# A change to a kernel

A Trainium2 kernel in Tile for eight cores. Each change is traced through the code before it is run; then its result is given, and at the end why.

## The inputs

From the reference program:

~~~python
kernel_name = 'mk_metaformer_d1_conv_nchw384_0df0a3'
~~~

The reference program's inputs, by name, type and shape, before any split over the cores:

~~~text
x: bfloat16 [8, 384, 32, 32]
L0_conv_qkv_w: bfloat16 [384, 1152]
L0_conv_qkv_b: bfloat16 [1152]
L0_conv_proj_w: bfloat16 [384, 384]
L0_conv_proj_b: bfloat16 [384]
L0_conv_mlp_w1: bfloat16 [2, 192]
L0_conv_mlp_b1: bfloat16 [192]
L0_conv_mlp_w2: bfloat16 [192, 8]
L0_conv_mlp_b2: bfloat16 [8]
L0_ffn_W1: bfloat16 [1536, 384]
L0_ffn_b1: bfloat16 [1536]
L0_ffn_W2: bfloat16 [384, 1536]
L0_ffn_b2: bfloat16 [384]
~~~

## The kernel

This version passes the check below.

~~~python
from contextlib import ExitStack
import ml_dtypes
import numpy as np
import concourse.bass as bass
from concourse import mybir
from concourse.libnrt import PhysicalAddress, get_dma_mask_from_physical, logical_to_physical_core_id
F = mybir.dt.float32
B = mybir.dt.bfloat16
ACT = mybir.ActivationFunctionType
ALU = mybir.AluOpType
AX = mybir.AxisListType
ET = mybir.EngineType
LIM = 127.99999
SHIFT = 60.0
SC = 48.0 ** -0.5
def input_shard_spec():
    return {"x": (("core_a", "core_b", "hbm"), None, None, None)}
def fl(ap):
    return ap.rearrange("p a b -> p (a b)")
def _consts():
    u, cc = np.meshgrid(31.0 - np.arange(63), 31.0 - np.arange(64), indexing="ij")
    rel = np.stack([u.reshape(-1), cc.reshape(-1), np.full(4032, 31.0)]).astype(ml_dtypes.bfloat16)
    return rel
def _group_masks():
    p, m = np.arange(128)[:, None], np.arange(12)[None]
    row = m * 128 + p
    m1 = -np.stack([(row // 307 == g) / (307.0 * 384.0) for g in range(5)], 1)
    m2 = -np.stack([(row[:, :3] // 76 == g) / (76.0 * 1536.0) for g in range(5)], 1)
    return np.concatenate([m1.reshape(128, 60), m2.reshape(128, 15)], 1).astype(np.float32)
def kernel(tc, ins, outs):
    nc = tc.nc
    x = ins["x"]
    qkv_w, qkv_b = ins["L0_conv_qkv_w"], ins["L0_conv_qkv_b"]
    proj_w, proj_b = ins["L0_conv_proj_w"], ins["L0_conv_proj_b"]
    mw1, mb1, mw2 = ins["L0_conv_mlp_w1"], ins["L0_conv_mlp_b1"], ins["L0_conv_mlp_w2"]
    W1, b1, W2, b2 = ins["L0_ffn_W1"], ins["L0_ffn_b1"], ins["L0_ffn_W2"], ins["L0_ffn_b2"]
    egrid = nc.dram_tensor("egrid", [8, 4032], B)
    bgrid = nc.dram_tensor("bgrid", [8, 4032], F)
    reld = nc.inline_tensor(_consts(), "reltab")
    idd = nc.inline_tensor(np.eye(128, dtype=np.float32), "ident")
    idbd = nc.inline_tensor(np.eye(128).astype(ml_dtypes.bfloat16), "identb")
    gmd = nc.inline_tensor(_group_masks(), "gmasks")
    pid = nc.sync.partition_id()
    with tc.sbuf_pool(name="c", bufs=1) as c, tc.sbuf_pool(name="w", bufs=2) as w, \
            tc.psum_pool(name="s", bufs=3) as psS, tc.psum_pool(name="pv", bufs=1) as psV, \
            tc.psum_pool(name="mi", bufs=1) as psM, ExitStack() as st:
        early = st.enter_context(ExitStack())
        ep = early.enter_context(tc.sbuf_pool(name="early", bufs=1))
        ms = st.enter_context(tc.manual_schedule(
            engines={ET.PE, ET.Activation, ET.DVE, ET.Pool, ET.SP}))
        ones = c.tile([128, 128], B, name="ones")
        nc.vector.memset(ones[:], 1.0)
        warm = c.tile([128, 512], B, name="warm")
        nc.vector.memset(warm[:], 1.0)
        rel = ep.tile([128, 4032], B, name="rel")
        w1s = c.tile([128, 192], B, name="w1s")
        for g in range(2):
            nc.sync.dma_start(out=w1s[32 * g:32 * g + 2], in_=mw1[:, :])
            nc.sync.dma_start(out=w1s[32 * g + 2:32 * g + 3], in_=mb1[:].unsqueeze(0))
            nc.gpsimd.dma_start(out=rel[32 * g:32 * g + 3], in_=reld[:, :])
        xt = c.tile([128, 3, 1024], B, name="xt")
        xv = x[0].rearrange("(k p) h w -> p k (h w)", p=128)
        for n in range(2):
            nc.scalar.dma_start(out=xt[:, :, n * 512:(n + 1) * 512], in_=xv[:, :, n * 512:(n + 1) * 512])
        nc.scalar.preload_act_table_set("gelu_and_others")
        idb = c.tile([128, 128], B, name="idb")
        nc.sync.dma_start(out=idb[:], in_=idbd[:, :])
        w2b = c.tile([128, 3, 8], B, name="w2b")
        nc.vector.memset(w2b[:], 0.0)
        wraw = c.tile([128, 3, 1152], B, name="wraw")
        nc.sync.dma_start(out=wraw[:], in_=qkv_w[:, :].rearrange("(k p) n -> p k n", p=128))
        nc.sync.dma_start(out=w2b[:, 0], in_=mw2[0:128, :])
        nc.sync.dma_start(out=w2b[0:64, 1], in_=mw2[128:192, :])
        nc.sync.dma_start(out=w2b[64:128, 2], in_=mw2[128:192, :])
        bqb = c.tile([128, 8], B, name="bqb")
        nc.vector.memset(bqb[:], 0.0)
        for hh in range(2):
            nc.sync.dma_start(
                out=bqb[hh * 64:hh * 64 + 48, 0:4],
                in_=qkv_b[0:384].rearrange("(j e d) -> e d j", e=2, d=48)[hh])
        idf = c.tile([128, 128], F, name="idf")
        nc.sync.dma_start(out=idf[:], in_=idd[:, :])
        w1t = c.tile([128, 3, 1536], B, name="w1t")
        nc.sync.dma_start_transpose(out=w1t[:], in_=W1[:, :])
        w2t = c.tile([128, 12, 384], B, name="w2t")
        nc.sync.dma_start_transpose(out=w2t[:], in_=W2[:, :])
        for hh in range(2):
            nc.sync.dma_start(
                out=bqb[hh * 64:hh * 64 + 48, 4:8],
                in_=qkv_b[768:1152].rearrange("(j e d) -> e d j", e=2, d=48)[hh])
        small = c.tile([128, 18], B, name="small")
        nc.sync.dma_start(out=small[:, 0:3], in_=proj_b[:].rearrange("(k p) -> p k", p=128))
        nc.sync.dma_start(out=small[:, 3:6], in_=b2[:].rearrange("(k p) -> p k", p=128))
        nc.sync.dma_start(out=small[:, 6:18], in_=b1[:].rearrange("(k p) -> p k", p=128))
        gmk = c.tile([128, 75], F, name="gmk")
        nc.sync.dma_start(out=gmk[:], in_=gmd[:, :])
        b2r = c.tile([128, 384], B, name="b2r")
        b1r = c.tile([128, 128], B, name="b1r")
        onesf = c.tile([128, 128], F, name="onesf")
        nc.vector.memset(onesf[:], 1.0)
        mhalf = c.tile([128, 4], F, name="mhalf")
        nc.vector.memset(mhalf[:], -0.5)
        w2f = c.tile([128, 3, 32], F, name="w2f")
        nc.vector.memset(w2f[:], 0.0)
        qT = [c.tile([128, 1024], B, name=f"qT{j}") for j in range(4)]
        kT = [c.tile([128, 1024], B, name=f"kT{j}") for j in range(4)]
        vs = [c.tile([128, 8, 2, 64], B, name=f"vs{j}") for j in range(4)]
        wqk = [c.tile([128, 3, 2, 2, 64], B, name=f"wqk{j}") for j in range(4)]
        for j in range(4):
            nc.vector.memset(wqk[j][:, :, :, :, 48:64], 0.0)
            nc.vector.memset(vs[j][:, :, :, 48:64], 1.0)
        wp = c.tile([128, 4, 384], B, name="wp")
        nc.gpsimd.memset(wp[:], 0.0)
        xn = c.tile([128, 3, 1024], B, name="xn", tag="xn")
        hidA = ep.tile([128, 4, 1008], F, name="hidA")
        hidB = ep.tile([128, 2, 1008], F, name="hidB")
        def warmup(ap, n):
            for _ in range(n):
                nc.tensor.matmul(ap, lhsT=ones[:], rhs=warm[:], start=True, stop=True)
        def relmm(i, pre):
            ps = psS.tile([128, 2, 512], F, name="ps", tag="s")
            warmup(ps[:, 0], pre)
            for e in range(1 if i < 4 else 2):
                for m in range(2):
                    g = slice(32 * m, 32 * m + 3)
                    if i < 4:
                        o = i * 1008 + m * 504
                        nc.tensor.matmul(ps[:, m, 0:504], lhsT=w1s[g, 0:128], rhs=rel[g, o:o + 504],
                                         start=True, stop=True)
                    else:
                        o = (2 * e + i - 4) * 1008 + m * 504
                        nc.tensor.matmul(ps[64 * e:64 * e + 64, m, 0:504], lhsT=w1s[g, 128:192],
                                         rhs=rel[g, o:o + 504], start=True, stop=True, skip_group_check=True)
            dst = hidA[:, i] if i < 4 else hidB[:, i - 4]
            nc.scalar.activation(dst.rearrange("p (m f) -> p m f", m=2), ps[:, :, 0:504], ACT.Gelu, scale=1.0 / 31.0)
        gp = []
        def gridmm(kc):
            for m in range(2):
                for q in range(4):
                    hid = hidA[:, q] if kc == 0 else hidB[:, q % 2]
                    nc.tensor.matmul(gp[m][32 * q:32 * q + 32, 0:504], lhsT=w2f[:, 0 if kc == 0 else 1 + q // 2],
                                     rhs=hid[:, m * 504:m * 504 + 504],
                                     start=(kc == 0), stop=(kc == 1), skip_group_check=True)
        def ln_sq(src, n):
            sq = w.tile([128, 3, 512], B, name="sq", tag="sq")
            sl = slice(n * 512, (n + 1) * 512)
            nc.vector.tensor_tensor(sq[:], src[:, :, sl], src[:, :, sl], op=ALU.mult)
            return sq
        def ln_sum(src, n, sq, pool, tag):
            ps = pool.tile([128, 512], F, name="lns", tag=tag)
            for i in range(4):
                for k in range(3):
                    o = n * 512 + i * 128
                    nc.tensor.matmul(ps[:, i:i + 1], lhsT=src[:, k, o:o + 128], rhs=ones[:, 0:1],
                                     start=(k == 0), stop=(k == 2), skip_group_check=True)
            for i in range(4):
                for k in range(3):
                    nc.tensor.matmul(ps[:, 4 + i:5 + i], lhsT=sq[:, k, i * 128:(i + 1) * 128], rhs=ones[:, 0:1],
                                     start=(k == 0), stop=(k == 2), skip_group_check=True)
            return ps
        def ln_small(ps, eps):
            s8 = w.tile([128, 8], F, name="s8", tag="s8")
            nc.vector.tensor_scalar(s8[:], ps[:, 0:8], 1.0 / 384.0, None, op0=ALU.mult)
            hl = w.tile([128, 12], B, name="hl", tag="hl")
            m2 = w.tile([128, 4], F, name="m2", tag="m2")
            nc.vector.tensor_tensor(m2[:], s8[:, 0:4], s8[:, 0:4], op=ALU.mult)
            var = w.tile([128, 4], F, name="var", tag="var")
            nc.vector.tensor_tensor(var[:], s8[:, 4:8], m2[:], op=ALU.subtract)
            nc.vector.tensor_scalar(var[:], var[:], 0.0, eps, op0=ALU.max, op1=ALU.add)
            nc.gpsimd.tensor_tensor(hl[:, 8:12], var[:], mhalf[:], op=ALU.pow)
            nc.vector.tensor_copy(hl[:, 0:4], s8[:, 0:4])
            nc.vector.tensor_tensor(hl[:, 4:8], s8[:, 0:4], hl[:, 0:4], op=ALU.subtract)
            return hl
        def bcol(ap):
            return ap.broadcast_to([128, 128])
        def ln_bm(hl, mb):
            for i in range(4):
                o = mb[:, i * 128:(i + 1) * 128]
                nc.tensor.matmul(o, lhsT=bcol(hl[:, i:i + 1]), rhs=idb[:], start=True, stop=False, skip_group_check=True)
                nc.tensor.matmul(o, lhsT=bcol(hl[:, 4 + i:5 + i]), rhs=idb[:], start=False, stop=True, skip_group_check=True)
        def ln_br(hl, rb):
            for i in range(4):
                nc.tensor.matmul(rb[:, i * 128:(i + 1) * 128], lhsT=bcol(hl[:, 8 + i:9 + i]), rhs=idb[:],
                                 start=True, stop=True, skip_group_check=True)
        def ln_d(src, n, mb):
            d = w.tile([128, 3, 512], B, name="d", tag="d")
            nc.vector.tensor_tensor(d[:], src[:, :, n * 512:(n + 1) * 512], mb.unsqueeze(1).broadcast_to([128, 3, 512]),
                                    op=ALU.subtract)
            return d
        def ln_r(rb, act):
            rs = w.tile([128, 512], B, name="rs", tag="rs")
            if act:
                nc.scalar.activation(rs[:], rb, ACT.Copy)
            else:
                nc.vector.tensor_copy(rs[:], rb)
            return rs
        def ln_m(dst, n, d, rs):
            nc.vector.tensor_tensor(dst[:, :, n * 512:(n + 1) * 512], d[:], rs[:].unsqueeze(1).broadcast_to([128, 3, 512]),
                                    op=ALU.mult)
        def wpad(j):
            for t in range(2):
                nc.gpsimd.tensor_copy(wqk[j][:, :, t, :, 0:48],
                                      wraw[:, :, t * 384 + j * 96:t * 384 + j * 96 + 96].rearrange("p k (e d) -> p k e d", e=2))
        def rev(n):
            hi = 1023 - n * 512
            lo = hi - 512
            return slice(hi, lo if lo >= 0 else None, -1)
        def qk_mm(j, t, n, ps):
            for k in range(3):
                nc.tensor.matmul(ps, lhsT=fl(wqk[j][:, k, t]), rhs=xn[:, k, n * 512:(n + 1) * 512],
                                 start=(k == 0), stop=(k == 2))
        wps = psM.tile([128, 512], F, name="wps", tag="mi")
        warmup(wps[:], 8)
        bqf = c.tile([128, 4], F, name="bqf")
        sq0 = ln_sq(xt, 0)
        sq1 = ln_sq(xt, 1)
        relmm(0, 0)
        relmm(1, 2)
        relmm(2, 2)
        st0 = ln_sum(xt, 0, sq0, psM, "mi")
        hl0 = ln_small(st0, 1e-6)
        relmm(3, 2)
        st1 = ln_sum(xt, 1, sq1, psV, "pv")
        hl1 = ln_small(st1, 1e-6)
        nc.vector.tensor_copy(w2f[:, :, 0:8], w2b[:])
        nc.vector.tensor_copy(bqf[:], bqb[:, 0:4])
        mb0 = psS.tile([128, 2, 512], F, name="mb0", tag="s")
        warmup(mb0[:, 0], 2)
        ln_bm(hl0, mb0[:, 0])
        br0 = psM.tile([128, 512], F, name="br0", tag="mi")
        ln_br(hl0, br0[:])
        d0 = ln_d(xt, 0, mb0[:, 0])
        rs0 = ln_r(br0[:], True)
        ln_m(xn, 0, d0, rs0)
        relmm(4, 2)
        relmm(5, 2)
        wpad(0)
        gp.append(psV.tile([128, 512], F, name="gp0", tag="pv"))
        gp.append(psM.tile([128, 512], F, name="gp1", tag="mi"))
        gridmm(0)
        mb1 = psS.tile([128, 2, 512], F, name="mb1", tag="s")
        ln_bm(hl1, mb1[:, 0])
        br1 = psS.tile([128, 512], F, name="br1", tag="s")
        ln_br(hl1, br1[:])
        d1 = ln_d(xt, 1, mb1[:, 0])
        rs1 = ln_r(br1[:], True)
        nc.scalar.preload_act_table_set("natural_log_exp_and_others")
        gridmm(1)
        kq0 = psS.tile([128, 2, 512], F, name="kq0", tag="s")
        warmup(kq0[:, 0], 1)
        qk_mm(0, 1, 0, kq0[:, 0])
        gm = c.tile([128, 2], F, name="gm")
        for m in range(2):
            nc.vector.tensor_reduce(gm[:, m:m + 1], gp[m][:, 0:504], AX.X, ALU.max)
        nc.vector.tensor_tensor(gm[:, 0:1], gm[:, 0:1], gm[:, 1:2], op=ALU.max)
        ln_m(xn, 1, d1, rs1)
        tp = psS.tile([128, 2, 512], F, name="tp", tag="s")
        nc.tensor.transpose(tp[0:1, 0, 0:128], gm[:, 0:1], idf[:])
        kq0q = psS.tile([128, 512], F, name="kq0q", tag="s")
        qk_mm(0, 0, 0, kq0q[:])
        nc.scalar.activation(kT[0][:, 0:512], kq0[:, 0], ACT.Copy)
        nc.scalar.activation(qT[0][:, rev(0)], kq0q[:], ACT.Identity, bias=bqf[:, 0:1])
        for j in range(1, 4):
            wpad(j)
        smf = c.tile([128, 18], F, name="smf")
        pbf, b2f, b1f = smf[:, 0:3], smf[:, 3:6], smf[:, 6:18]
        for hh in range(2):
            nc.sync.dma_start(
                out=wp[hh * 64:hh * 64 + 48],
                in_=proj_w[:, :].rearrange("(j e d) n -> e d j n", e=2, d=48)[hh])
        early.close()
        att = st.enter_context(ExitStack())
        ptp = att.enter_context(tc.sbuf_pool(name="pt", bufs=20, reuse_waits="tile"))
        ea = att.enter_context(tc.sbuf_pool(name="ea", bufs=1, reuse_waits="tile"))
        E = [ea.tile([128, 2, 63, 32], B, name=f"E{j}") for j in range(4)]
        gr = c.tile([1, 32], F, name="gr")
        gz = c.tile([128, 1], F, name="gz")
        gr4 = c.tile([1, 4, 32], F, name="gr4")
        nbias = c.tile([128, 1], F, name="nbias")
        eg = c.tile([128, 2, 504], B, name="eg")
        def gmax():
            nc.vector.tensor_reduce(gr[:], tp[0:1, 0, 0:128].rearrange("p (q h) -> p h q", q=4), AX.X, ALU.max)
            nc.vector.tensor_copy(gr4[:], gr[:].unsqueeze(1).broadcast_to([1, 4, 32]))
            nc.tensor.matmul(tp[:, 1, 0:1], lhsT=fl(gr4[:]), rhs=onesf[0:1, 0:1], start=True, stop=True)
            nc.vector.tensor_scalar(nbias[:], tp[:, 1, 0:1], -1.0, SHIFT, op0=ALU.mult, op1=ALU.add)
            nc.vector.tensor_copy(gz[:], gp[1][:, 503:504])
            qk(0)
            qk(1)
        def egrid_exp():
            for m in range(2):
                nc.scalar.activation(eg[:, m], gp[m][:, 0:504], ACT.Exp, bias=nbias[:, 0:1])
            for q in range(4):
                (nc.sync if q % 2 else nc.gpsimd).dma_start(out=egrid[:, q * 1008:(q + 1) * 1008],
                                                            in_=fl(eg[32 * q:32 * q + 8]))
            for lo, hi in ((16, 32), (32, 60), (0, 16)):
                for e in range(2):
                    for a in range(4):
                        (nc.gpsimd if lo == 16 and e else nc.sync).dma_start(
                            out=E[0][32 * a:32 * a + 32, e, lo:hi],
                            in_=bass.AP(tensor=egrid, offset=e * 4032 + (a + lo) * 64,
                                        ap=[[1, 32], [64, hi - lo], [1, 32]]))
            for j in range(1, 4):
                for a in range(4):
                    nc.sync.dma_start(
                        out=E[j][32 * a:32 * a + 32].rearrange("p e r w -> p (e r) w")[:, 0:123],
                        in_=bass.AP(tensor=egrid, offset=2 * j * 4032 + a * 64, ap=[[1, 32], [64, 123], [1, 32]]))
        def kq1():
            ps = psS.tile([128, 2, 512], F, name="kq1", tag="s")
            qk_mm(0, 1, 1, ps[:, 0])
            qk_mm(0, 0, 1, ps[:, 1])
            nc.vector.tensor_copy(kT[0][:, 512:1024], ps[:, 0])
            nc.vector.tensor_scalar(qT[0][:, rev(1)], ps[:, 1], bqf[:, 0:1], None, op0=ALU.add)
        def mi_tile(pv):
            if pv:
                return psV.tile([128, 512], F, name="mip", tag="pv")
            return psM.tile([128, 512], F, name="mim", tag="mi")
        def q_proj(j, n, pv=False):
            ps = mi_tile(pv)
            qk_mm(j, 0, n, ps[:])
            if pv:
                return lambda: nc.scalar.activation(qT[j][:, rev(n)], ps[:], ACT.Identity, bias=bqf[:, j:j + 1])
            return lambda: nc.vector.tensor_scalar(qT[j][:, rev(n)], ps[:], bqf[:, j:j + 1], None, op0=ALU.add)
        def k_proj(j, n, pv=False):
            ps = mi_tile(pv)
            qk_mm(j, 1, n, ps[:])
            if pv:
                return lambda: nc.scalar.activation(kT[j][:, n * 512:(n + 1) * 512], ps[:], ACT.Copy)
            return lambda: nc.vector.tensor_copy(kT[j][:, n * 512:(n + 1) * 512], ps[:])
        vtile = []
        def v_proj(j, n, pv=False):
            ps = mi_tile(pv)
            for i in range(4):
                kt = 4 * n + i
                for k in range(3):
                    nc.tensor.matmul(ps[:, i * 96:(i + 1) * 96], lhsT=xn[:, k, kt * 128:(kt + 1) * 128],
                                     rhs=wraw[:, k, 768 + j * 96:864 + j * 96], start=(k == 0), stop=(k == 2),
                                     skip_group_check=True)
            vtile[:] = [ps]
            return lambda: nc.vector.tensor_copy(vs[j][:, 4 * n:4 * n + 4, :, 0:48],
                                                 ps[:, 0:384].rearrange("p (t e d) -> p t e d", t=4, e=2))
        oT = [c.tile([128, 1024], B, name=f"oT{j}") for j in range(4)]
        def norm_a(j, n, pv):
            lr = w.tile([128, 4, 2], F, name="lr", tag="lr")
            ou = w.tile([128, 512], B, name="ou", tag=f"ou{(2 * j + n) % 2}")
            v = pv[:].rearrange("p (q h d) -> p q h d", q=4, h=2)
            nc.vector.reciprocal(lr[:], v[:, :, :, 48])
            nc.vector.tensor_tensor(ou[:].rearrange("p (q h d) -> p q h d", q=4, h=2), v,
                                    lr[:].unsqueeze(3).broadcast_to([128, 4, 2, 64]), op=ALU.mult)
            return ou
        def norm_d(ou, mi=False, to=None):
            rb = mi_tile(not mi) if to is None else to
            for q in range(4):
                nc.tensor.matmul(rb[:, q * 128:(q + 1) * 128], lhsT=ou[:, q * 128:(q + 1) * 128], rhs=idb[:],
                                 start=True, stop=True, skip_group_check=True)
            return rb
        def norm_e(j, n, rb):
            nc.vector.tensor_copy(oT[j][:, rev(1 - n)], rb[:])
        nq = c.tile([128, 4, 2], F, name="nq")
        nqf = c.tile([128, 2], F, name="nqf")
        chk = c.tile([1, 8], F, name="chk")
        flag = c.tile([1, 1], mybir.dt.int32, name="flag")
        def norms_sq(j, i):
            sq = w.tile([128, 1024], B, name=f"nsq{i}", tag=f"nsq{i}")
            src = (qT, kT)[i][j]
            nc.vector.tensor_tensor(sq[:], src[:], src[:], op=ALU.mult)
            nsq[j, i] = sq
        def norms_mm(j, pv=False):
            ps = mi_tile(pv)
            for i, sq in enumerate([nsq.pop((a, b)) for a in (j, j + 1) for b in range(2)]):
                for b in range(8):
                    o = 16 * i + 2 * b
                    nc.tensor.matmul(ps[:, o:o + 2], lhsT=sq[:, b * 128:(b + 1) * 128], rhs=hsel[:],
                                     start=True, stop=True, skip_group_check=True)
            return lambda: nc.vector.tensor_reduce(
                nq[:, j:j + 2].rearrange("p j i -> p (j i)"), ps[:, 0:64].rearrange("p (i f) -> p i f", i=4), AX.X, ALU.max)
        nsq = {}
        def check_a(pv=False):
            nc.vector.tensor_reduce(nqf[:], nq[:].rearrange("p j i -> p i j"), AX.X, ALU.max)
            ps = mi_tile(pv)
            nc.tensor.transpose(ps[0:1, 0:128], nqf[:, 0:1], idf[:])
            nc.tensor.transpose(ps[0:1, 128:256], nqf[:, 1:2], idf[:])
            nc.tensor.transpose(ps[0:1, 256:384], gz[:], idf[:])
            def ev():
                nc.vector.tensor_reduce(chk[:, 0:2], ps[0:1, 0:256].rearrange("p (i f) -> p i f", i=2), AX.X, ALU.max)
                dd = c.tile([1, 8], F, name="dd")
                nc.vector.tensor_tensor(dd[:], gr[:, 0:8], ps[0:1, 288:296], op=ALU.subtract)
                nc.vector.tensor_reduce(chk[:, 2:3], dd[:], AX.X, ALU.max)
                nc.vector.tensor_scalar(chk[:, 3:4], chk[:, 0:1], chk[:, 1:2], SC * SC, op0=ALU.mult, op1=ALU.mult)
                nc.vector.tensor_scalar(chk[:, 2:3], chk[:, 2:3], -1.0, SHIFT + 71.0, op0=ALU.mult, op1=ALU.add)
                nc.vector.tensor_scalar(chk[:, 2:3], chk[:, 2:3], 0.0, None, op0=ALU.max)
                nc.vector.tensor_tensor(chk[:, 4:5], chk[:, 2:3], chk[:, 2:3], op=ALU.mult)
                nc.vector.tensor_scalar(chk[:, 5:6], chk[:, 3:4], 4.0, chk[:, 4:5], op0=ALU.mult, op1=ALU.subtract)
                nc.vector.tensor_scalar(chk[:, 6:7], chk[:, 3:4], -400.0, chk[:, 5:6], op0=ALU.add, op1=ALU.max)
                nc.vector.tensor_scalar(chk[:, 7:8], chk[:, 6:7], 0.0, None, op0=ALU.is_gt)
                nc.vector.tensor_copy(flag[:], chk[:, 7:8])
            return ev
        def check_load():
            flagv.append(nc.values_load(flag[:], engines=(ET.PE, ET.Activation, ET.DVE, ET.Pool, ET.SP), min_val=0, max_val=1))
        flagv = []
        nm1 = c.tile([128, 5], F, name="nm1")
        nm2 = c.tile([128, 5], F, name="nm2")
        gms = c.tile([128, 75], F, name="gms")
        def bin_sums(pv=False):
            ps = mi_tile(pv)
            for m in range(12):
                for k in range(3):
                    nc.tensor.matmul(ps[:, m:m + 1], lhsT=w1t[:, k, m * 128:(m + 1) * 128], rhs=ones[:, 0:1],
                                     start=(k == 0), stop=(k == 2), skip_group_check=True)
            for m in range(3):
                for k in range(12):
                    nc.tensor.matmul(ps[:, 12 + m:13 + m], lhsT=w2t[:, k, m * 128:(m + 1) * 128], rhs=ones[:, 0:1],
                                     start=(k == 0), stop=(k == 11), skip_group_check=True)
            def ev():
                for o, n in ((0, 12), (12, 3)):
                    v = slice(5 * o, 5 * (o + n))
                    nc.vector.tensor_tensor(gms[:, v].rearrange("p (g m) -> p g m", g=5),
                                            gmk[:, v].rearrange("p (g m) -> p g m", g=5),
                                            ps[:, o:o + n].unsqueeze(1).broadcast_to([128, 5, n]), op=ALU.mult)
            return ev
        def bin_means(pv=False):
            ps = mi_tile(pv)
            nc.tensor.matmul(ps[:, 0:75], lhsT=onesf[:], rhs=gms[:], start=True, stop=True)
            def ev():
                nc.vector.tensor_reduce(nm1[:], ps[:, 0:60].rearrange("p (g m) -> p g m", g=5), AX.X, ALU.add)
                nc.vector.tensor_reduce(nm2[:], ps[:, 60:75].rearrange("p (g m) -> p g m", g=5), AX.X, ALU.add)
            return ev
        def bin_apply(wt, g, gs, nm):
            v = wt[:, :, g * gs:(g + 1) * gs]
            nc.scalar.activation(v, v, ACT.Sign, bias=nm[:, g:g + 1])
        def vbias(pv=False):
            ps = mi_tile(pv)
            for m in range(3):
                for j in range(4):
                    nc.tensor.matmul(ps[:, m:m + 1], lhsT=wp[:, j, m * 128:(m + 1) * 128], rhs=bqb[:, 4 + j:5 + j],
                                     start=(j == 0), stop=(j == 3), skip_group_check=True)
            def ev():
                nc.vector.tensor_copy(smf[:], small[:])
                nc.vector.tensor_tensor(pbf, pbf, ps[:, 0:3], op=ALU.add)
            return ev
        t = c.tile([128, 3, 1024], B, name="t")
        tn = c.tile([128, 3, 1024], B, name="tn", tag="xn")
        def proj(n, m, ev=True):
            ps = psS.tile([128, 512], F, name="psp", tag="s")
            sl = slice(n * 512, (n + 1) * 512)
            nc.tensor.matmul(ps[:], lhsT=idb[:], rhs=xt[:, m, sl], start=True, stop=False)
            for j in range(4):
                nc.tensor.matmul(ps[:], lhsT=wp[:, j, m * 128:(m + 1) * 128], rhs=oT[j][:, sl],
                                 start=False, stop=(j == 3))
            if not ev:
                return lambda: nc.scalar.activation(t[:, m, sl], ps[:], ACT.Identity, bias=pbf[:, m:m + 1])
            nc.scalar.activation(t[:, m, sl], ps[:], ACT.Identity, bias=pbf[:, m:m + 1])
        def proj_sq(n, m):
            sl = slice(n * 512, (n + 1) * 512)
            if n not in sq2:
                sq2[n] = w.tile([128, 3, 512], B, name="sq", tag="sq")
            nc.vector.tensor_tensor(sq2[n][:, m], t[:, m, sl], t[:, m, sl], op=ALU.mult)
        l2, sq2 = {}, {}
        def ln2_a(n):
            st_ = ln_sum(t, n, sq2[n], psM, "mi")
            l2[n] = ln_small(st_, 1e-5)
        def ln2_b(n, mid=None):
            mb = psS.tile([128, 2, 512], F, name="mb2", tag="s")
            ln_bm(l2[n], mb[:, 0])
            ev = mid() if mid else None
            br = psV.tile([128, 512], F, name="br2", tag="pv")
            ln_br(l2[n], br[:])
            d = ln_d(t, n, mb[:, 0])
            rs = ln_r(br[:], True)
            if ev:
                ev()
            ln_m(tn, n, d, rs)
        def exact_attention():
            Ef = [E[j][:].rearrange("p e r w -> p (e r w)").bitcast(F) for j in range(4)]
            relx = E[0][:].rearrange("p e r w -> p (e r w)")
            hA = Ef[1][:, 0:1008]
            bgs = Ef[1][:, 1008:2016].rearrange("p (m f) -> p m f", m=2)
            sb = Ef[0][:, 0:1024]
            pe_ = Ef[1][:, 0:1024]
            st_ = w.tile([128, 8], F, name="lr", tag="lr")
            gx = [psV.tile([128, 512], F, name="gx0", tag="pv"), psM.tile([128, 512], F, name="gx1", tag="mi")]
            nc.sync.dma_start(out=relx[0:3], in_=reld[:, :])
            for q in range(4):
                for half in range(2):
                    ch = 128 if half == 0 else 64
                    ps = psS.tile([128, 2, 512], F, name="psx", tag="s")
                    for m in range(2):
                        o = q * 1008 + m * 504
                        nc.tensor.matmul(ps[0:ch, m, 0:504], lhsT=w1s[0:3, half * 128:half * 128 + ch],
                                         rhs=relx[0:3, o:o + 504], start=True, stop=True)
                    nc.scalar.activation(hA[0:ch].rearrange("p (m f) -> p m f", m=2), ps[0:ch, :, 0:504], ACT.Gelu,
                                         scale=1.0 / 31.0)
                    for m in range(2):
                        nc.tensor.matmul(gx[m][32 * q:32 * q + 32, 0:504], lhsT=w2f[0:ch, half],
                                         rhs=hA[0:ch, m * 504:m * 504 + 504], start=(half == 0), stop=(half == 1),
                                         skip_group_check=True)
            for m in range(2):
                nc.vector.tensor_copy(bgs[:, m], gx[m][:, 0:504])
            for q in range(4):
                nc.sync.dma_start(out=bgrid[:, q * 1008:(q + 1) * 1008], in_=fl(bgs[32 * q:32 * q + 8]))
            nc.scalar.preload_act_table_set("natural_log_exp_and_others")
            for h in range(8):
                j, hh = h // 2, h % 2
                r = slice(64 * hh, 64 * hh + 64)
                bw = Ef[2 + h % 2][:, 0:1920].rearrange("p (r w) -> p r w", w=32)
                for a in range(4):
                    nc.sync.dma_start(out=bw[32 * a:32 * a + 32],
                                      in_=bass.AP(tensor=bgrid, offset=h * 4032 + a * 64, ap=[[1, 32], [64, 60], [1, 32]]))
                for qb in range(8):
                    ps = psS.tile([128, 2, 512], F, name="psx", tag="s")
                    for m in range(2):
                        nc.tensor.matmul(ps[:, m], lhsT=qT[j][r, qb * 128:(qb + 1) * 128],
                                         rhs=kT[j][r, m * 512:(m + 1) * 512], start=True, stop=True)
                    nc.vector.scalar_tensor_tensor(sb, in0=fl(ps[:]), scalar=SC, in1=fl(bw[:, 4 * qb:4 * qb + 32]),
                                                   op0=ALU.mult, op1=ALU.add)
                    nc.vector.tensor_reduce(st_[:, 0:1], sb, AX.X, ALU.max)
                    nc.vector.tensor_scalar(st_[:, 1:2], st_[:, 0:1], -1.0, None, op0=ALU.mult)
                    nc.scalar.activation(pe_, sb, ACT.Exp, bias=st_[:, 1:2])
                    nc.vector.tensor_reduce(st_[:, 2:3], pe_, AX.X, ALU.add)
                    nc.vector.reciprocal(st_[:, 3:4], st_[:, 2:3])
                    nc.vector.tensor_scalar(pe_, pe_, st_[:, 3:4], None, op0=ALU.mult)
                    pt_ = psS.tile([128, 2, 512], F, name="ptx", tag="s")
                    for kt in range(8):
                        nc.tensor.transpose(fl(pt_[:])[:, kt * 128:(kt + 1) * 128], pe_[:, kt * 128:(kt + 1) * 128], idf[:])
                    pb = ptp.tile([128, 2, 512], B, name="p")
                    nc.scalar.activation(fl(pb[:]), fl(pt_[:]), ACT.Copy)
                    po = psV.tile([128, 512], F, name="pox", tag="pv")
                    for kt in range(8):
                        nc.tensor.matmul(po[r, 0:128], lhsT=vs[j][:, kt, hh], rhs=fl(pb[:])[:, kt * 128:(kt + 1) * 128], start=(kt == 0), stop=(kt == 7))
                    hi = 1023 - 128 * qb
                    nc.vector.tensor_copy(oT[j][r, hi:(hi - 128 if hi >= 128 else None):-1], po[r, 0:128])
        units = [(j, n, kt) for j in range(4) for n in range(2) for kt in range(8)]
        N = len(units)
        C = N // 2
        fill, dve = {}, {}
        def at(step, f, *a):
            fill.setdefault(step, []).append((f, a))
        def dv(step, f, *a):
            dve.setdefault(step, []).append((f, a))
        at(0, bin_sums)
        at(1, bin_means)
        at(1, v_proj, 0, 0, True)
        at(2, v_proj, 0, 1)
        at(2, q_proj, 1, 0, True)
        at(3, k_proj, 1, 0)
        at(3, k_proj, 1, 1, True)
        at(4, v_proj, 1, 0)
        at(4, v_proj, 1, 1, True)
        at(5, q_proj, 1, 1)
        at(5, vbias, True)
        queue = []
        for j in (2, 3):
            for dl, f, n in ((-1, q_proj, 0), (-1, k_proj, 0), (1 if j == 2 else 0, k_proj, 1), (2 if j == 2 else 0, q_proj, 1), (3, v_proj, 0), (5, v_proj, 1)):
                queue.append((8 * j + dl, 8 * j - 10, f, (j, n)))
        for j, cs in enumerate(((15, 14), (17, 16), (20, 19), (25, 24))):
            for i in range(2):
                dv(cs[i], norms_sq, j, i)
        queue.append((22, 18, norms_mm, (0,)))
        queue.append((26, 26, norms_mm, (2,)))
        queue.append((27, 27, check_a, ()))
        stile, ptile, pvt = {}, {}, {}
        def qk(i):
            j, n, kt = units[i]
            s = psS.tile([128, 2, 512], F, name="s", tag="s")
            qo = 512 * (1 - n)
            for hh in range(2):
                r = slice(64 * hh, 64 * hh + 64)
                nc.tensor.matmul(s[:, hh], lhsT=kT[j][r, kt * 128:(kt + 1) * 128], rhs=qT[j][r, qo:qo + 512],
                                 start=True, stop=True)
            stile[i] = s
        def soft(i):
            p = ptp.tile([128, 2, 512], B, name="p")
            nc.scalar.activation(p[:], stile.pop(i)[:], ACT.Exp, scale=SC)
            ptile[i] = p
        def mult(i):
            j, n, kt = units[i]
            p = ptile[i]
            ro = 4 * kt + 16 * (1 - n)
            ew = E[j][:, :, ro:ro + 16].rearrange("p e a b -> p e (a b)")
            (nc.gpsimd if i % 8 in ((0, 2, 5) if i >= 16 else (0, 4)) and i < N - 5 else nc.vector).tensor_tensor(p[:], p[:], ew, op=ALU.mult)
        def pvm(i):
            j, n, kt = units[i]
            if kt == 0 and (j, n) not in pvt:
                pvt[j, n] = psV.tile([128, 512], F, name="pv", tag="pv")
            pv = pvt[j, n]
            p = ptile.pop(i)
            for q in range(4):
                for hh in range(2):
                    o = 128 * q + 64 * hh
                    nc.tensor.matmul(pv[:, o:o + 64], lhsT=p[:, hh, q * 128:(q + 1) * 128], rhs=vs[j][:, kt, hh],
                                     start=(kt + o == 0), stop=(kt == 7), skip_group_check=True)
        gmax()
        nc.vector.memset(w1t[:, :, 1535:1536], 0.0)
        nc.vector.memset(w2t[:, :, 380:384], 0.0)
        hsel = c.tile([128, 2], B, name="hsel")
        nc.vector.memset(hsel[:], 0.0)
        nc.vector.memset(hsel[0:64, 0:1], 1.0)
        nc.vector.memset(hsel[64:128, 1:2], 1.0)
        MS = 3
        evs, normq, half = [], [], None
        nmul = npv = 0
        mulcy = {}
        cy = 0
        def norm1(j, n, ou):
            rb = norm_d(ou, True)
            return lambda: norm_e(j, n, rb)
        def pv_batch():
            nonlocal npv, half
            if npv < N - 8 and npv + 3 in mulcy and mulcy[npv + 3] < cy - 1 + (2 if cy >= C else 0):
                for i in range(npv, npv + 4):
                    pvm(i)
                npv += 4
                j, n, kt = units[npv - 1]
                if kt == 7 and (j, n) != (3, 0):
                    half = (j, n)
        while cy < C or npv < N - 8 or half or queue:
            if cy < C:
                if cy == 0:
                    egrid_exp()
                soft(2 * cy)
                soft(2 * cy + 1)
                if cy == 0:
                    kq1()
                if cy + 1 < C:
                    qk(2 * cy + 2)
                    qk(2 * cy + 3)
            crossed = half is not None
            if half:
                normq.append((cy + 1, norm1, half + (norm_a(*half, pvt.pop(half)),)))
                half = None
            late = cy >= C - 1
            if not late:
                for f in evs:
                    f()
                evs = []
            for f, a in dve.pop(cy, []):
                f(*a)
            todo = list(range(nmul, min(N, 2 * cy, nmul + (3 if cy < 12 else 4)))) if cy >= MS else []
            for i in todo:
                mult(i)
                mulcy[i] = cy
            nmul += len(todo)
            if late:
                for f in evs:
                    f()
                evs = []
            if not crossed:
                pv_batch()
            for f, a in fill.pop(cy, []):
                evs.append(f(*a))
            if not evs:
                ready = sorted((q for q in queue if q[1] <= cy), key=lambda q: q[0])
                if normq and normq[0][0] <= cy < C - 1 and not (ready and ready[0][0] <= cy + 1):
                    _, f, a = normq.pop(0)
                    evs.append(f(*a))
                elif ready:
                    queue.remove(ready[0])
                    evs.append(ready[0][2](*ready[0][3]))
            if crossed:
                pv_batch()
            cy += 1
        ou0 = norm_a(3, 0, pvt.pop((3, 0)))
        for i in range(nmul, N):
            mult(i)
        for f in evs:
            f()
        check_load()
        left = [a for _, f, a in normq]
        left.insert(0, (3, 0, ou0))
        assert len(left) <= 3
        for g in range(5):
            bin_apply(w1t, g, 307, nm1)
        for b_, src in ((b2r, b2[:]), (b1r, b1[1408:1536])):
            nc.sync.dma_start(out=b_[:], in_=src.unsqueeze(0).broadcast_to(list(b_.shape)))
            nc.gpsimd.tensor_scalar(b_[:], b_[:], 1.0 / 128.0, None, op0=ALU.mult)
        for n in range(2):
            sq2[n] = w.tile([128, 3, 512], B, name="sq", tag="sq")
        def rest():
            ln2_a(0)
            proj(1, 0)
            ln2_b(0, lambda: proj(1, 1, False))
            proj(1, 2)
            for m in range(3):
                proj_sq(1, m)
        with tc.If(flagv[0] > 0) as cmp_:
            exact_attention()
            for g in range(5):
                bin_apply(w2t, g, 76, nm2)
            for m in range(3):
                proj(0, m)
                proj_sq(0, m)
            rest()
        with cmp_.Else():
            pvt[3, 1] = psM.tile([128, 512], F, name="pv31", tag="mi")
            for g in range(4):
                bin_apply(w2t, g, 76, nm2)
            for i in range(npv, N - 5):
                pvm(i)
            for k, (j_, n_, o_) in enumerate(left):
                norm_e(j_, n_, norm_d(o_, to=psS.tile([128, 512], F, name=f"rbs{k}", tag="s")))
            for i in range(N - 5, N - 2):
                pvm(i)
            proj(0, 0)
            proj(0, 1)
            proj_sq(0, 0)
            bin_apply(w2t, 4, 76, nm2)
            for i in range(N - 2, N):
                pvm(i)
            ou = norm_a(3, 1, pvt.pop((3, 1)))
            proj(0, 2)
            rb = norm_d(ou)
            proj_sq(0, 1)
            proj_sq(0, 2)
            norm_e(3, 1, rb)
            rest()
        att.close()
        lt = st.enter_context(tc.sbuf_pool(name="late", bufs=1, reuse_waits="tile"))
        def gscale(mx, tp, tag):
            mx1 = c.tile([128, 1], F, name="mx1" + tag)
            nc.vector.tensor_reduce(mx1[:], mx[:], AX.X, ALU.max)
            nc.tensor.matmul(tp, lhsT=mx1[:, 0:1].broadcast_to([128, 128]), rhs=idq[:], start=False, stop=True)
            g = c.tile([128, 4], F, name="g" + tag)
            nc.vector.tensor_reduce(g[:, 0:1], tp, AX.X, ALU.max)
            nc.vector.reciprocal(g[:, 2:3], g[:, 0:1])
            return g[:, 2:3]
        def geps(tp):
            nc.tensor.matmul(tp, lhsT=onesf[:], rhs=epsq[:], start=True, stop=False)
        idq = lt.tile([128, 128], F, name="idq")
        epsq = lt.tile([128, 128], F, name="epsq")
        limt = lt.tile([128, 1], F, name="limt")
        tl = lt.tile([128, 3, 1024], F, name="tl")
        y = lt.tile([128, 12, 1024], B, name="y")
        mx = c.tile([128, 24], F, name="mx")
        def ffn1(n, m, i):
            pool, tag = (psV, "pv") if i == 0 or (i > 4 and i % 4 == 3) else (psS, "s")
            sl = slice(n * 512, (n + 1) * 512)
            ps = pool.tile([128, 512], F, name="psf", tag=tag)
            last = i == 23
            if last:
                nc.scalar.preload_act_table_set("gelu_and_others")
                nc.tensor.matmul(ps[:], lhsT=b1r[:], rhs=warm[:], start=True, stop=False)
            for k in range(3):
                nc.tensor.matmul(ps[:], lhsT=w1t[:, k, m * 128:(m + 1) * 128], rhs=tn[:, k, sl],
                                 start=(k == 0 and not last), stop=(k == 2))
            if not last:
                nc.scalar.activation(y[:, m, sl], ps[:], ACT.Identity, bias=b1f[:, m:m + 1])
            nc.vector.tensor_reduce(mx[:, 12 * n + m:12 * n + m + 1], ps[:] if last else y[:, m, sl], AX.X, ALU.max, apply_absolute_value=True)
            if last:
                nc.scalar.activation(y[:, m, sl], ps[:], ACT.Copy)
        for m in range(6):
            ffn1(0, m, m)
            if m == 1:
                ln2_a(1)
        ln2_b(1)
        ev57 = lt.tile([128, 3, 3072], B, name="ev57")
        def sends(cc, items):
            for arm in tc.SwitchCoreId([ET.Pool], n=512):
                r = arm.logical % 8
                def phys(q):
                    return logical_to_physical_core_id(arm.logical - r + q, arm.node_id_4, trn_type="TRN2")
                dst = phys(0)
                pa = PhysicalAddress.from_phys(dst)
                total = {}
                if all(q != r for q, *_ in items):
                    cc.wait_entry_barrier(synchronizes=[items[0][1]])
                for q, d_ap, s_ap, k in items:
                    mask = get_dma_mask_from_physical(phys(q), dst)
                    total.setdefault(k, [0, []])
                    total[k][0] += bin(mask).count("1")
                    total[k][1].append(d_ap)
                    if q == r:
                        cc.remote_dma(d_ap, s_ap, remote_sem=cc.sems[k], pid=pa.pnc, routing_id=pa.rid,
                                      dma_engine_mask=mask)
                if r == 0:
                    for k, (n, aps) in total.items():
                        cc.wait_inc(cc.sems[k], n, acquire=aps)
        ev = [lt.tile([128, 4, 512], B, name=f"ev{i}") for i in range(6)]
        cc = st.enter_context(tc.collective(replica_groups=[list(range(8))],
                                            shared_outs=[ev57[:]] + [e[:] for e in ev], sems=7))
        sends(cc, [(5 + r, ev57[:, r], fl(t[:]), 6) for r in range(3)])
        for k in tc.Switch({ET.SP: pid}, 8):
            if k == 0:
                for r in range(3):
                    nc.sync.dma_start(out=outs[0][5 + r].rearrange("(k p) h w -> p k (h w)", p=128),
                                      in_=ev57[:, r].rearrange("p (k f) -> p k f", k=3))
        nc.gpsimd.tensor_scalar(idq[:], idf[:], 1.0 / 128.0, None, op0=ALU.mult)
        nc.gpsimd.memset(epsq[:], 1e-5 / 16384.0)
        nc.gpsimd.memset(limt[:], LIM)
        for m in range(3):
            nc.gpsimd.tensor_scalar(tl[:, m], t[:, m], -LIM, None, op0=ALU.add)
        for i in range(6, 24):
            ffn1(i // 12, i % 12, i)
        gt = psS.tile([128, 2, 512], F, name="gt", tag="s")
        accs = [psS.tile([128, 2, 512], F, name=f"acc{o}", tag="s") for o in range(2)]
        acc = [accs[0][:, 0], accs[1][:, 0], accs[0][:, 1], accs[1][:, 1],
               psV.tile([128, 512], F, name="acc2", tag="pv")[:], psM.tile([128, 512], F, name="acc3", tag="mi")[:]]
        def bias2(i):
            nc.tensor.matmul(acc[i], lhsT=b2r[:, (i // 2) * 128:(i // 2 + 1) * 128], rhs=warm[:], start=True, stop=False)
        geps(gt[:, 0, 0:128])
        bias2(5)
        s1 = gscale(mx, gt[:, 0, 0:128], "1")
        for i in range(5):
            bias2(i)
        warmup(gt[:, 1], 2)
        def ffn2(m, o, n, a=0, b=512):
            nc.tensor.matmul(acc[2 * o + n][:, a:b], lhsT=w2t[:, m, o * 128:(o + 1) * 128],
                             rhs=y[:, m, n * 512 + a:n * 512 + b], start=False, stop=(m == 11))
        for m in range(12):
            for sl in ((slice(0, 256), slice(256, 512), slice(512, 1024)) if m == 0 else (slice(0, 1024),)):
                nc.scalar.activation(y[:, m, sl], y[:, m, sl], ACT.Gelu, scale=s1)
                nc.vector.tensor_scalar(y[:, m, sl], y[:, m, sl], LIM, None, op0=ALU.min)
            if m < 8:
                for n in range(2):
                    for a, b in (((0, 256), (256, 512)) if m + n == 0 else ((0, 512),)):
                        for o in range(3):
                            ffn2(m, o, n, a, b)
        pieces = [(o, n) for o in range(3) for n in range(2)]
        z = [lt.tile([128, 512], F, name=f"z{i}") for i in range(4)]
        ob = [tn[:, o, n * 512:(n + 1) * 512] for o, n in pieces]
        mz = c.tile([128, 6], F, name="mz")
        def zev(i):
            nc.vector.tensor_reduce(mz[:, i:i + 1], acc[i], AX.X, ALU.max, apply_absolute_value=True)
        for i, (o, n) in enumerate(pieces):
            for m in range(8, 12):
                ffn2(m, o, n)
            if i == 2:
                zev(0)
                zev(2)
            if i == 3:
                zev(1)
            if i >= 3:
                zev(i)
        geps(gt[:, 1, 0:128])
        s2 = gscale(mz, gt[:, 1, 0:128], "2")
        for i, (o, n) in enumerate(pieces):
            if i == 0:
                nc.vector.tensor_scalar(z[0][:], acc[0], s2, LIM, op0=ALU.mult, op1=ALU.min)
                nc.vector.scalar_tensor_tensor(ob[0], in0=z[0][:], scalar=-LIM, in1=t[:, 0, 0:512], op0=ALU.max, op1=ALU.add)
                continue
            nc.scalar.activation(z[i % 4][:], acc[i], ACT.Relu, scale=s2, bias=limt[:, 0:1])
            nc.vector.scalar_tensor_tensor(ob[i], in0=z[i % 4][:], scalar=2.0 * LIM, in1=tl[:, o, n * 512:(n + 1) * 512],
                                           op0=ALU.min, op1=ALU.add)
        for grp in ((0, 1), (2, 3), (4, 5)):
            sends(cc, [(r, ev[i][:, r - 1], ob[i], i) for i in grp for r in range(1, 5)])
        for k in tc.Switch({ET.SP: pid}, 8):
            if k == 0:
                for own, i in ((1, 0), (1, 1), (1, 2), (0, 0), (0, 1), (1, 3), (1, 4), (0, 2), (1, 5), (0, 3), (0, 4), (0, 5)):
                    o, n = pieces[i]
                    rows = slice(0, 1) if own else slice(1, 5)
                    dst = outs[0][rows, o * 128:(o + 1) * 128].rearrange("r p h w -> p r (h w)")[:, :, n * 512:(n + 1) * 512]
                    nc.sync.dma_start(out=dst, in_=ob[i].unsqueeze(1) if own else ev[i][:])
~~~

## The check

Each version is built for the chip and then run in the instruction-level simulator with its race detector on. The run must end, and the outputs must be finite and agree with the reference within bounds. A version can fail by a data race, a semaphore race, a deadlock, NaN or inf, wrong values, a read of memory that it has not written, or a refusal by the build. The simulator fills memory that was never written with NaN and refuses most reads of bytes that still belong to an earlier tile. Tile gives a tile its slot at its first write; tiles of one tag take their slots in the order in which the code first writes them, while other ready work may be reordered; a deadlock over slots is found when the kernel is built.

## Change 1, to the kernel above

~~~diff
--- before.py
+++ after.py
@@ -605,10 +605,13 @@
             return lambda: norm_e(j, n, rb)
         def pv_batch():
             nonlocal npv, half
-            if npv < N - 8 and npv + 3 in mulcy and mulcy[npv + 3] < cy - 1 + (2 if cy >= C else 0):
-                for i in range(npv, npv + 4):
+            def ok(i):
+                return i in mulcy and mulcy[i] < cy - 1 + (2 if cy >= C else 0)
+            if cy >= 6 and npv < N - 8 and ok(npv) and ok(npv + 1):
+                nb = 4 if npv % 8 <= 4 and all(ok(i) for i in range(npv + 2, min(npv + 6, N - 8))) else 2
+                for i in range(npv, npv + nb):
                     pvm(i)
-                npv += 4
+                npv += nb
                 j, n, kt = units[npv - 1]
                 if kt == 7 and (j, n) != (3, 0):
                     half = (j, n)
~~~

### Trace

1. Hunk by hunk. There is a single hunk, in `pv_batch`. A helper `ok(i)` replaces the test on `mulcy[npv + 3]`, a guard `cy >= 6` is added, and the batch size `nb` becomes 2 or 4. It touches the emission order of `pvm` on PE, the "pv" bank of `psV` (bufs=1), the release of `p` slots (bufs=20), and through `half` the timing of `norm_a`, `normq`, `queue` and the "mi" bank of `psM`. No tile, shape or instruction kind is new.

2. Names and scope. `ok` reads `mulcy`, `cy` and `C` from the kernel's scope; `npv` and `half` stay nonlocal. `npv` changes only after the loop over `pvm`. These lines close on the Python alone.

3. When each product is emitted. `todo` gives: i 0-2 at cy 3, 3-5 at cy 4, 6-8 at cy 5, 9-11 at cy 6, 12-13 at cy 7, 14-15 at cy 8, and from there `mulcy[i] = i//2 + 1`.

4. First trips of `pv_batch`.
 cy 6: ok(0..5), nb 4, npv 4.
 cy 7: ok(9) asks 6 < 6, false, nb 2, npv 6.
 cy 8: 6 % 8 = 6, nb 2, npv 8, `half = (0,0)`.
 cy 9: ok(8..13) with 7 < 8, nb 4, npv 12.
 cy 10: ok(16) asks 9 < 9, false, nb 2, npv 14.
 cy 11: npv 16, `half = (0,1)`.
 From cy 12 npv starts at 2cy-8; the first pair passes (cy-3 < cy-1), and npv+4 has mulcy cy-1, so nb stays 2.
 cy 31: units 54, 55, npv 56.

5. Can a batch step over a unit boundary, so that `kt == 7` is missed and `half` is never set? npv is always even. A 4 needs `npv % 8 <= 4`, so it ends at 8k at most; from 6 only a 2 is taken. Every multiple of 8 is hit. At the end, npv 52 with a 4 would stop at 56 as well, and 54 takes 2. So `npv == N - 8` exactly, as `range(npv, N - 5)` in the Else arm expects, and `pvt.pop((3, 0))` finds its tile.

6. Does accumulation survive the split? `start=(kt + o == 0)` clears the bank only once per unit, the first time; the other columns of kt 0 then meet clear bits and overwrite, the rule the Trainium skill gives on its PSUM page. Matmuls between the halves go to "s" or "mi" tiles, which are other banks. No `True` filler is emitted after cy 5.

7. Is the "pv" bank free at cy 6? The last filler there is `at(5, vbias, True)`, whose evacuation runs in `evs` of cy 6, ahead of the products and the uncrossed `pv_batch`. Without the new guard, cy 5 would pass ok(0) (3 < 4) before `vbias`; `cy >= 6` closes that.

8. Unit changeover. At cy 12 `norm_a(0,1)` is emitted first, and being crossed, the batch starts only at the end of the cycle. PE's pvm(16) waits for DVE's read, which waits for pvm(15), emitted at cy 11, whose products date from cy 8. There is no cycle.

9. `p` slots. Before the batch of cycle cy, soft has reached 2cy+1 and npv is 2cy-8, so ten tiles are live. Earlier the worst is cy 6: 14 tiles, none yet released. cy 8: 18 allocated less 6, so 12. All lie under 20, so ACT never waits for a later `pvm`.

10. Does the later `half` starve `queue` or `normq`? By hand from cy 6: q20, k20, k21, q21, norm(0,0) at 10, v20 at 11, v21 at 12, norm(0,1) at 13, q30 14, k30 15, k31 16, norm(1,0) 17, norms_mm(0) 18, q31 19, v30 20, norm(1,1) 21, v31 22, norm(2,0) 25, norms_mm(2) 26, check_a 27, norm(2,1) 29 (29 < 31). One "mi" job is emitted per cycle, and each is evacuated at the next.

11. Consumers of those jobs. qk(32) is emitted at cy 15, qk(48) at 23, qk(52) at 25, qk(56) at 27; pvm(32) at 20, pvm(48) at 28, pvm(52) at 30. Every producer comes earlier. `norms_mm(0)` at 18 precedes `norms_sq(2,1)` at 19, which needs a freed "nsq1" slot; `norms_sq(3, ...)` at 24 and 25 follow q31's evacuation at 20.

12. `left`. `normq` is empty at the end, so `left` holds only (3,0) and `assert len(left) <= 3` holds. The `ou` tags never have an unconsumed pair, since each norm follows its `norm_a` one cycle on. In both arms `psM` is empty: the last job, norm(2,1), is evacuated at cy 30.

13. Weighing. No fault was met. The riskiest point is the first `pvm` into the one "pv" bank after `vbias`, closed by `if cy >= 6`; next come unit boundaries, closed by `npv % 8 <= 4`. The forecast is that the changed batching passes.

Verdict before the run: it passes the check (chance of passing: 94 in 100).

### Result

The version passed the check.

## Why change 1 passed

A near version deadlocked:

~~~text
concourse.bass_interp.DeadlockException: Deadlock detected!
Tile mip_746 (needed by I-747, InstMatmult from kernel.py::434) is waiting for a slot of tag 'pv' of pool 'pv' (bufs=1); all of that tag's slots are held by pv_725.
If the tiles on a line above must be live at the same time, raise bufs= for their tag or give some of them another tag.
Core 0, ins I-748, InstMatmult from kernel.py::434 deadlocked waiting for instruction I-747, InstMatmult from kernel.py::434 to start in instruction I-748
Core 0, ins I-749, InstMatmult from kernel.py::434 deadlocked waiting for instruction I-748, InstMatmult from kernel.py::434 to start in instruction I-749
[cut]
~~~

From that version to this one:

~~~diff
--- before.py
+++ after.py
@@ -606,8 +606,11 @@
         def pv_batch():
             nonlocal npv, half
-            if npv < N - 8 and npv + 1 in mulcy and max(mulcy[npv], mulcy[npv + 1]) < cy - 1 + (2 if cy >= C else 0):
-                for i in range(npv, npv + 2):
+            def ok(i):
+                return i in mulcy and mulcy[i] < cy - 1 + (2 if cy >= C else 0)
+            if cy >= 6 and npv < N - 8 and ok(npv) and ok(npv + 1):
+                nb = 4 if npv % 8 <= 4 and all(ok(i) for i in range(npv + 2, min(npv + 6, N - 8))) else 2
+                for i in range(npv, npv + nb):
                     pvm(i)
-                npv += 2
+                npv += nb
                 j, n, kt = units[npv - 1]
                 if kt == 7 and (j, n) != (3, 0):
~~~

The main risk in starting attention-times-V in smaller batches is the single "pv" slot (`psV`, bufs=1), which the fillers of the first cycles also use. The last of these is `at(5, vbias, True)`. In a cycle that is not crossed, `pv_batch()` is emitted before `fill.pop(cy, [])`. At cy 5 products 0 and 1 carry `mulcy` 3, and 3 < 4, so a pair test without a floor on `cy` opens there. `pvm(0)` then takes the slot with its first write and keeps it until `norm_a` has read the finished unit.

That is what the near version did. Its test was `max(mulcy[npv], mulcy[npv + 1])`, and its message says the "mip" tile waits for the slot "held by pv_725". That "mip" is the one of `vbias`, the only "pv" filler of cy 5: counted back from `def pv_batch` at line 606 of the diff, line 434 of the message is the matmul in `vbias`. PE takes its instructions in the written order, so the later `pvm` that would finish the unit stand behind the stuck matmul.

Here `if cy >= 6` moves the first `pvm` to cy 6, where `evs` evacuates `vbias` before the batch. In the kernel before the change `mulcy[npv + 3]` did that work: product 3 has 4, and 4 < 4 fails at cy 5. The deciding rule, slot at first write with bufs=1, comes from the stated check and the message.

On a chip. No chip run of this version is shown, and a pass in the simulator leaves that open.

The trace in hindsight. Step 7 decided it and names the real cause: ok(0) passes at cy 5, ahead of `vbias`, and the guard closes that. The near version's message agrees.

Step 4 is false at the end: "nb stays 2" and "cy 31: units 54, 55, npv 56". At cy 30 npv is 52, 52 % 8 = 4, and the look-ahead is cut by `min(npv + 6, N - 8)` to products 54 and 55. Both have `mulcy` 28, and 28 < 29, so nb is 4 and npv reaches 56 at cy 30. Step 5 covers that case, so the conclusion stands.

The pass settles the slot order and the final npv.

To carry over. When a change lets accumulation start earlier in a one-slot PSUM tag, find the first cycle in which the new test opens and check that every other user of that tag either has been emitted and evacuated before it, or is emitted only after the finished accumulation has been read.
